# A change to a kernel

A Trainium2 kernel in raw Bass. Each change is traced through the code before it is run; then its result is given, and at the end why.

## The inputs

The reference program's inputs, by name, type and shape:

~~~text
x: float32 [6250, 128]
src: int32 [200000]
dst: int32 [200000]
L0_gnn_W1: float32 [256, 128]
L0_gnn_b1: float32 [128]
L0_gnn_W2: float32 [128, 1]
L0_gnn_b2: float32 [1]
L0_gnn_Wl: float32 [128, 128]
L0_gnn_bl: float32 [128]
L1_gnn_W1: float32 [128, 128]
L1_gnn_b1: float32 [128]
L1_gnn_R1: float32 [128, 128]
L1_gnn_W2: float32 [128, 128]
L1_gnn_b2: float32 [128]
L1_gnn_R2: float32 [128, 128]
~~~

## The kernel

This version passes the check below. Parts that the changes do not touch are left out, as marked.

~~~python
import numpy as np
from contextlib import ExitStack
import concourse.bass as bass
from concourse import mybir
from concourse.alu_op_type import AluOpType as ALU
F32 = mybir.dt.float32
BF16 = mybir.dt.bfloat16
I32 = mybir.dt.int32
U8 = mybir.dt.uint8
I16 = mybir.dt.int16
F8 = mybir.dt.float8e4
ACT = mybir.ActivationFunctionType
# ... lines 13 to 17 left out
TILES = -(-NODES // P)
# ... lines 19 to 60 left out
CAP_BY_RANK = ((25, 16, 15, 14) + (13,) * 2 + (12,) * 3 + (11,) * 4 + (10,) * 5 + (9,) * 6 + (8,) * 6 + (7,) * 5
# ... lines 62 to 65 left out
CAP = tuple(CAP_BY_RANK[rank_of_place(u)] for u in range(TILES))
CAP_ALL = sum(CAP)
FIRST = tuple(sum(CAP[0:u]) for u in range(TILES))
HOT_CAP = (11, 9, 8, 8, 7, 7, 7)
HOTS = RANGES
CAP_LEFT = tuple(HOT_CAP[u // RANGE] if u % RANGE == 0 else CAP[u] for u in range(TILES))
WCOLS = RCOLS + P
assert WCOLS == 2 * BANK and len(HOT_CAP) == HOTS and all(CAP_LEFT[u] <= CAP[u] for u in range(TILES))
TINY = 1e-30
assert max(CAP) <= NEAR
# ... lines 76 to 90 left out
def gnn(nc, x_in, src_in, dst_in, w1_in, b1_in, w2_in, b2_in, wl_in, bl_in,
# ... lines 92 to 109 left out
    with ExitStack() as whole:
# ... lines 111 to 684 left out
        with ExitStack() as ctx:
# ... lines 686 to 772 left out
            def _(dve):
# ... lines 774 to 847 left out
                for u in range(TILES):
                    own.did(dve.memset(cap[:, u:u + 1], float(CAP[u])))
# ... lines 850 to 899 left out
        with ExitStack() as ctx:
            sb, ps, sem = tensors(ctx)
            at = sb("l_at", [P, 1])
# ... lines 903 to 922 left out
            def _(dve):
                def body(t, blocks, before):
                    base = t * 2 + before * 6 + 1
                    dve.wait_ge(v_did, base)
                    dve.tensor_copy(at[:, :], row_info[:, bass.ds(t, 1), 0]).then_inc(v_did, 1)
                    dve.tensor_copy(left[:, :], row_info[:, bass.ds(t, 1), 1]).then_inc(v_did, 1)
                    with dve.Fori(0, blocks) as b:
# ... lines 930 to 932 left out
                        dve.tensor_scalar(where[:, :], at[:, :], float(EDGES_PAD - BLOCK), None,
                                          ALU.min).then_inc(v_did, 1)
                        dve.wait_ge(v_did, done + 1)
                        dve.sem_inc(where_made, 1)
                        dve.tensor_scalar(at[:, :], at[:, :], float(BLOCK), None, ALU.add).then_inc(v_did, 1)
                        dve.tensor_scalar(valid[:, :], iota_block[:, :], left[:, :], None,
                                          ALU.is_lt).then_inc(v_did, 1)
                        dve.wait_ge(v_did, done + 3)
                        dve.tensor_scalar(left[:, :], left[:, :], float(-BLOCK), None,
                                          ALU.add).then_inc(v_did, 1)
                        dve.wait_ge(block_fetched, n * 16 + 16)
                        dve.scalar_tensor_tensor(shifted[:, :], fetched[:, :], float(-ZERO_ROW), valid[:, :],
                                                 ALU.add, ALU.mult).then_inc(v_did, 1)
                        dve.wait_ge(v_did, done + 5)
                        dve.wait_ge(block_written, n * 32 + 1)
                        dve.tensor_scalar(laid[:, :], shifted[:, :], float(ZERO_ROW), None,
                                          ALU.add).then_inc(v_did, 1)
                        dve.wait_ge(v_did, done + 6)
                        dve.sem_inc(block_laid, 1)
                with is_slow(dve):
                    dve.sem_inc(v_did, 1)
                    dve.sem_inc(block_laid, 1)
                    tile_loop(dve, body)
            @block.gpsimd
            def _(pool):
                def body(t, blocks, before):
                    with pool.Fori(0, blocks) as b:
                        n = before + b
                        pool.wait_ge(where_made, n + 1)
                        pool.wait_ge(block_laid, n + 1)
                        turn(pool, turns)
                        pool.indirect_dma_start(fetched[:, :], None, nbrs,
                                                bass.IndirectOffsetOnAxis(where[:, 0:1], 0)
                                                ).then_inc(block_fetched, 16)
                with is_slow(pool):
                    tile_loop(pool, body)
            @block.sync
            def _(sp):
                def body(t, blocks, before):
                    first = tile_value(sp, G_OFF, t, SLOTS_MAX // GROUP - BLOCK // GROUP)
                    with sp.Fori(0, blocks) as b:
                        n = before + b
                        sp.wait_ge(block_written, n * 32 + 1)
                        turn(sp, turns)
                        sp.wait_ge(block_laid, n + 2)
                        at_group = nc.s_assert_within(
                            first + b * (BLOCK // GROUP), 0, (SLOTS_MAX - BLOCK) // GROUP,
                            skip_runtime_bounds_check_because="SLOTS_MAX bounds all tiles' slots")
                        sp.dma_start(slots[:, bass.ds(at_group * GROUP, BLOCK)],
                                     laid[:, :]).then_inc(block_written, 16)
                        sp.dma_start(slot_tile[:, bass.ds(at_group, BLOCK // GROUP)],
                                     tile_ids[0:1, bass.ds(t, 1), :].squeeze(1)).then_inc(block_written, 16)
                with is_slow(sp):
                    sp.sem_inc(block_written, 1)
                    tile_loop(sp, body)
                    total = tile_value(sp, B_OFF, LTILES - 1, BLOCKS_MAX)
                    sp.wait_ge(block_written, total * 32 + 33)
                    turn(sp, turns)
        SELECTS = RANGES * TILES
        CHUNK = RANGE
        CHUNKS_OF = TILES // CHUNK
        AT_END = SELECTS
        def allowed_at(caps, g, ahead):
            return g * SELECTS // sum(caps) - ahead
        def ring_places(caps, tiles, ring, flows):
            places, recent, at = [], [], 0
            for n in range(tiles):
                size = caps[n % TILES]
                if at + size > ring:
                    at = 0
                under = [m for m, first, end in recent if first < at + size and at < end]
                recent = [r for r in recent if not (r[1] < at + size and at < r[2])] + [(n, at, at + size)]
                places.append((at, max(under + [n - flows]) + 1))
                at += size
            return places
        def landed_counts(caps, tiles, flows):
            sums, counts = [0] * flows, []
            for n in range(tiles):
                sums[n % flows] += 16 * caps[n % TILES]
                counts.append(sums[n % flows])
            return counts
# ... lines 1014 to 1023 stand in the diff
        FOURS = TILES // COLS * COLS
        MASK_AT = ((1, 4, 6), (3, 7, 9))
        whole_mask = ExitStack()
        mask_r = whole_mask.enter_context(nc.sbuf_tensor("mask_r", [P, TILES, TILES], F32))
        with nc.cleanup_on_exit(), ExitStack() as ctx:
            sb, ps, _ = tensors(ctx)
            sem = nc.alloc_semaphore
            own_b = sb("a_own_b", [P, TILES + 1, D])
            minus_bt = sb("a_minus_bt", [P, NODES_PAD])
            source = [sb(f"a_source{e}", [P, CHUNK, D]) for e in range(2)]
            parts = sb("a_parts", [P, TILES, 3, D], BF16)
            pick_row = [sb(f"a_pick_row{e}", [P, WCOLS], BF16) for e in range(A_PICKS)]
            choice = [sb(f"a_choice{e}", [P, CHUNK, WCOLS], F8) for e in range(3)]
            hidden = [sb(f"a_hidden{e}", [P, RCOLS]) for e in range(A_HIDDEN)]
            mask_t = sb("a_mask_t", [P, RCOLS])
            ring = sb("a_ring", [P, A_RING, D])
            value = sb("a_value", [P, CAP_ALL])
            same = sb("a_same", [P, CAP_ALL + 1])
            inner = sb("a_inner", [P, CAP_ALL])
            run = sb("a_run", [P, CAP_ALL])
            to_node = sb("a_to_node", [P, CAP_ALL])
            spare = sb("a_spare", [P, CAP_ALL])
            cell = sb("a_cell", [P, CAP_ALL], I32)
            row_at = sb("a_row_at", [P, TILES], I32)
            far_rows = sb("a_far_rows", [P, GROUP, D])
            far_slots = sb("a_far_slots", [P, GROUP], I32)
            far_tile = sb("a_far_tile", [1, 1], I32)
            far_logit = sb("a_far_logit", [P, GROUP])
            far_value = sb("a_far_value", [P, GROUP])
            far_cell = sb("a_far_cell", [P, GROUP], I32)
            w2_col = sb("a_w2_col", [P, 2 * WIDTH - 1])
            minus_w2 = sb("a_minus_w2", [P, P])
            w2_row = sb("a_w2_row", [P, D])
            b2 = sb("a_b2", [P, 1])
            wide = [ps(f"a_wide{q}", [P, 2 * BANK]) for q in range(2)]
            logits = ps("a_logits", [P, 2 * BANK])
            turned = ps("a_turned", [P, HEAD, D])
            mask_turned = ps("a_mask_turned", [P, HEAD, P])
            w2_clear = sem("a_w2_clear")
            own_loaded = [sem(f"a_own_loaded{a}") for a in range(RANGES)]
            own_turned = sem("a_own_turned")
            bt_made = sem("a_bt_made")
            source_loaded = [sem(f"a_source_loaded{e}") for e in range(2)]
            rest_made = sem("a_rest_made")
            parts_made = sem("a_parts_made")
            pick_loaded = [sem(f"a_pick_loaded{e}") for e in range(A_PICKS)]
            choice_made = sem("a_choice_made")
            choice_stored = [sem(f"a_choice_stored{e}") for e in range(3)]
            selected = sem("a_selected")
            taken = sem("a_taken")
            dotted = sem("a_dotted")
            masks_made = sem("a_masks_made")
            masks_turned = sem("a_masks_turned")
            masks_copied = sem("a_masks_copied")
            landed = [sem(f"a_landed{f}") for f in range(A_FLOWS)]
            rows_did = sem("a_rows_did")
            cells_did = sem("a_cells_did")
            logit_made = sem("a_logit_made")
            weight_made = sem("a_weight_made")
            value_made = sem("a_value_made")
            cells_stored = sem("a_cells_stored")
            slots_laid = sem("a_slots_laid")
            far_loaded = sem("a_far_loaded")
            far_gathered = [sem(f"a_far_gathered{e}") for e in range(2)]
            far_used = sem("a_far_used")
            far_did = sem("a_far_did")
            far_logits_made = sem("a_far_logits_made")
            far_weighed = sem("a_far_weighed")
            far_valued = sem("a_far_valued")
            far_added = [sem(f"a_far_added{e}") for e in range(2)]
            block = ctx.enter_context(nc.Block())
            @block.sync
            def _(sp):
                def load_source(c):
                    if c >= 2:
                        sp.wait_ge(parts_made, 3 * (c - 1))
                    sp.dma_start(source[c % 2][:, :, :],
                                 table_a[c * RCOLS:(c + 1) * RCOLS, :].rearrange("(t p) f -> p t f", p=P)
                                 ).then_inc(source_loaded[c % 2], 16)
                def store_choice(m):
                    a, c, e = m // CHUNKS_OF, m % CHUNKS_OF, m % 3
                    sp.wait_ge(choice_made, CHUNK * (m + 1))
                    sp.dma_start(chosen[a, :, c * CHUNK:(c + 1) * CHUNK, :],
                                 choice[e][:, :, :].bitcast(U8)).then_inc(choice_stored[e], 16)
                def lay_slots(t):
                    if t:
                        sp.wait_ge(slots_laid, 32 * t)
                    first = sp.value_load(tile_info[0:1, QUICK_OFF + t:QUICK_OFF + t + 1], min_val=0,
                                          max_val=SPARE_GROUP)
                    sp.dma_start(slots[:, bass.ds(first * GROUP, NEAR - CAP[t])], near[:, t, CAP[t]:NEAR]
                                 ).then_inc(slots_laid, 16)
                    sp.dma_start(slot_tile[:, bass.ds(first, BLOCK // GROUP)], tile_ids[0:1, t, :]
                                 ).then_inc(slots_laid, 16)
                def lay_left(i):
                    sp.wait_ge(slots_laid, 32 * (TILES + i))
                    first = sp.value_load(tile_info[0:1, HOT_OFF + i:HOT_OFF + i + 1], min_val=0,
                                          max_val=SPARE_GROUP)
                    sp.dma_start(slots[:, bass.ds(first * GROUP, NEAR - HOT_CAP[i])],
                                 near_left[:, i, HOT_CAP[i]:NEAR]).then_inc(slots_laid, 16)
                    sp.dma_start(slot_tile[:, bass.ds(first, BLOCK // GROUP)], tile_ids[0:1, i * RANGE, :]
                                 ).then_inc(slots_laid, 16)
                def load_own(a):
                    sp.dma_start(own_b[:, a * RANGE:(a + 1) * RANGE, :], rows_by_rank[a, :, :, OWN_B_AT:OWN_H_AT]
                                 ).then_inc(own_loaded[a], 16)
                load_source(0)
                load_own(0)
                load_source(1)
                for a in range(1, RANGES):
                    load_own(a)
                sp.wait_ge(w2_clear, 1)
                sp.dma_start(w2_col[:, WIDTH - 1:WIDTH], w2_in).then_inc(w_loaded, 16)
                sp.dma_start(w2_row[:, :], bc(w2_in.rearrange("k o -> o k"), [P, D])).then_inc(w_loaded, 16)
                sp.dma_start(b2[:, :], bc(b2_in.rearrange("(o n) -> o n", o=1), [P, 1])).then_inc(w_loaded, 16)
                for m in range(RANGES * CHUNKS_OF):
                    if m + 2 < CHUNKS_OF:
                        load_source(m + 2)
                    store_choice(m)
                    if m < TILES:
                        lay_slots(m)
                for i in range(HOTS):
                    lay_left(i)
                bodies = bodies_of(sp)
                sp.wait_ge(slots_laid, 32 * (TILES + HOTS))
                with sp.Fori(0, bodies) as j:
                    sp.wait_ge(far_used, j + 1)
                    turn(sp, turns)
                    sp.dma_start(far_slots[:, :], slots[:, bass.ds(j * GROUP, GROUP)]).then_inc(far_loaded, 16)
                    sp.dma_start(far_tile[:, :], slot_tile[:, bass.ds(j, 1)]).then_inc(far_loaded, 16)
                for e in range(3):
                    sp.wait_ge(choice_stored[e], len(range(e, RANGES * CHUNKS_OF, 3)) * 16)
            @block.gpsimd
            def _(pool):
                def gather_tile(u):
                    at, after = A_PLACES[u]
                    if after > 0:
# ... lines 1159 to 1166 stand in the diff
                def store_tile(u):
                    pool.wait_ge(value_made, u + 1)
                    for j in range(FIRST[u], FIRST[u] + CAP[u]):
                        pool.indirect_dma_start(mask_cells, bass.IndirectOffsetOnAxis(cell[:, j:j + 1], 0),
                                                value[:, j:j + 1], None).then_inc(cells_stored, 16)
                for u in range(TILES + A_BEHIND):
                    if u < TILES:
                        gather_tile(u)
                    if u >= A_BEHIND:
                        store_tile(u - A_BEHIND)
                bodies = bodies_of(pool)
                pool.sem_inc(far_used, 1)
                with pool.Fori(0, bodies) as j:
                    pool.wait_ge(far_loaded, j * 32 + 32)
                    turn(pool, turns)
                    for s in range(GROUP):
                        pool.indirect_dma_start(far_rows[:, s, :], None, table_a,
                                                bass.IndirectOffsetOnAxis(far_slots[:, s:s + 1], 0)
                                                ).then_inc(far_gathered[s % 2], 16)
                    pool.wait_ge(far_valued, j + 1)
                    pool.wait_ge(cells_stored, CAP_ALL * 16)
                    turn(pool, turns)
                    for s in range(GROUP):
                        pool.indirect_dma_start(mask_cells, bass.IndirectOffsetOnAxis(far_cell[:, s:s + 1], 0),
                                                far_value[:, s:s + 1], None, compute_op=ALU.add
                                                ).then_inc(far_added[s % 2], 16)
                        pool.wait_ge(far_added[s % 2], j * 32 + (16 + s // 2 * 16))
                        turn(pool, turns)
                    pool.sem_inc(far_used, 1)
            @block.scalar
            def _(act):
                def load_pick(n):
                    a, s, e = n // TILES, n % TILES, n % A_PICKS
                    if n >= A_PICKS:
                        act.wait_ge(choice_made, n - A_PICKS + 1)
                    act.dma_start(pick_row[e][:, :], bc(picks[s:s + 1, a * WCOLS:(a + 1) * WCOLS], [P, WCOLS])
                                  ).then_inc(pick_loaded[e], 16)
                def convert(c, m):
                    if m == 0:
                        act.wait_ge(source_loaded[c % 2], (c // 2 + 1) * 16)
                    else:
                        act.wait_ge(rest_made, 2 * c + m)
                    act.copy(parts[:, c * CHUNK:(c + 1) * CHUNK, m, :], source[c % 2][:, :, :]).then_inc(parts_made, 1)
                def negate_own(a, h, first, count):
                    u = a * RANGE + first
                    act.wait_ge(own_turned, 2 * a + h + 1)
                    act.mul(minus_bt[:, u * P:(u + count) * P], turned[:, 0:count, :].rearrange("p c m -> p (c m)"),
                            -1.0).then_inc(bt_made, 1)
                def make_masks(a):
                    act.wait_ge(dotted, (a + 1) * TILES)
                    if a:
                        act.wait_ge(masks_turned, 2 * a)
                    act.activation(mask_t[:, :], logits[:, 0:RCOLS], ACT.Sigmoid, bias=b2[:, :]).then_inc(masks_made, 1)
                def weigh_tile(u):
                    mine = slice(FIRST[u], FIRST[u] + CAP[u])
                    act.wait_ge(logit_made, u + 1)
                    act.activation(value[:, mine], value[:, mine], ACT.Sigmoid, bias=b2[:, :]
                                   ).then_inc(weight_made, 1)
                for n in range(A_PICKS):
                    load_pick(n)
                for half in HALVES:
                    negate_own(0, *half)
                for m in range(3):
                    convert(0, m)
                act.wait_ge(w_loaded, (3 + 3) * 16)
                for n in range(SELECTS):
                    a, s = n // TILES, n % TILES
                    c, m = s // CHUNK + 1, s % CHUNK
                    if a == 0 and c < CHUNKS_OF and m in (0, 2, 4):
                        convert(c, m // 2)
                    if n + A_PICKS < SELECTS:
                        load_pick(n + A_PICKS)
                    if a < RANGES - 1 and s in TURN_AT:
                        negate_own(a + 1, *HALVES[TURN_AT.index(s)])
                    if a and s == 2:
                        make_masks(a - 1)
                    for u in range(TILES):
                        if n == WEIGHED_AT[u] + 1:
                            weigh_tile(u)
                for u in range(TILES):
                    if WEIGHED_AT[u] + 1 >= SELECTS:
# ... lines 1248 to 1256 left out
            def _(pe):
# ... lines 1258 to 1264 left out
                def select(n):
                    a, s, q, e = n // TILES, n % TILES, n % 2, n // CHUNK % 3
                    if a == 0 and s % CHUNK == 0:
                        pe.wait_ge(parts_made, 3 * (s // CHUNK + 1))
                    pe.wait_ge(choice_made, n + 1)
                    if n >= 2:
                        pe.wait_ge(taken, n - 1)
                    for part in range(3):
                        for lo_c, hi_c in ((0, BANK), (BANK, RCOLS)):
                            last = pe.matmul(wide[q][:, lo_c:hi_c], parts[:, s, part, :],
                                             choice[e][:, s % CHUNK, lo_c:hi_c], start=(part == 0),
# ... lines 1276 to 1284 left out
                def dot(a, first, count):
                    pe.wait_ge(taken, a * TILES + first + count)
# ... lines 1287 to 1307 left out
                for n in range(SELECTS):
# ... lines 1309 to 1318 left out
                    for half, at in zip(HALVES, MASK_AT):
                        if a and s == at[1]:
# ... lines 1321 to 1325 left out
            def _(dve):
                rows = Count(dve, rows_did)
                cells = Count(dve, cells_did)
                def split(c, m):
                    dve.wait_ge(parts_made, 3 * c + m + 1)
                    dve.tensor_tensor(source[c % 2][:, :, :], source[c % 2][:, :, :],
                                      parts[:, c * CHUNK:(c + 1) * CHUNK, m, :], ALU.subtract).then_inc(rest_made, 1)
                def compare(n):
                    m, s = n // CHUNK, n % CHUNK
                    dve.wait_ge(pick_loaded[n % A_PICKS], (n // A_PICKS + 1) * 16)
                    if s == 0 and m >= 3:
                        dve.wait_ge(selected, CHUNK * (m - 2))
                        dve.wait_ge(choice_stored[m % 3], m // 3 * 16)
                    dve.tensor_scalar(choice[m % 3][:, s, :], pick_row[n % A_PICKS][:, :], one_up[:, :], None,
                                      ALU.is_equal, saturate=False).then_inc(choice_made, 1)
                def take(n):
                    a, s = n // TILES, n % TILES
                    dve.wait_ge(selected, n + 1)
                    if s == 0:
                        dve.wait_ge(bt_made, 2 * a + 2)
                    if n >= A_HIDDEN:
                        dve.wait_ge(dotted, n - A_HIDDEN + 1)
                    dve.tensor_tensor(hidden[n % A_HIDDEN][:, :], wide[n % 2][:, 0:RCOLS],
                                      minus_bt[:, a * RCOLS:(a + 1) * RCOLS], ALU.max).then_inc(taken, 1)
                def copy_masks(a, h, first, count):
                    u = a * RANGE + first
                    dve.wait_ge(masks_turned, 2 * a + h + 1)
                    by_four = mask_turned[:, 0:count, :].rearrange("p c (g r) -> p c r g", r=WIDTH)
                    for g in range(COLS):
                        dve.tensor_scalar(mask_r[:, u:u + count, 0:FOURS].rearrange("p c (r g) -> p c r g", g=COLS)[:, :, :, g],
                                          by_four[:, :, 0:FOURS // COLS, g], TINY, None, ALU.max)
                    dve.tensor_scalar(mask_r[:, u:u + count, FOURS:TILES], mask_turned[:, 0:count, FOURS // COLS:FOURS // COLS + 1],
                                      TINY, None, ALU.max).then_inc(masks_copied, 1)
                def find_cells():
                    cells.did(dve.memset(inner[:, :], 1.0))
                    cells.did(dve.memset(same[:, :], 0.0))
                    cells.did(dve.tensor_scalar(row_at[:, :], node_i[:, :], PITCH_BITS, None,
                                                ALU.logical_shift_left))
                    for u in range(TILES):
                        mine = slice(FIRST[u], FIRST[u] + CAP[u])
                        cells.did(dve.tensor_copy(to_node[:, mine], near[:, u, 0:CAP[u]]))
                        cells.did(dve.tensor_scalar(spare[:, mine], iota_block[:, 0:CAP[u]], float(ZERO_ROW + 1), None,
                                                    ALU.add))
                    cells.wait()
                    for u in range(TILES):
                        cells.did(dve.memset(inner[:, FIRST[u] + CAP[u] - 1:FIRST[u] + CAP[u]], 0.0))
                    cells.wait()
                    cells.did(dve.tensor_tensor(same[:, 1:CAP_ALL], to_node[:, 0:CAP_ALL - 1], to_node[:, 1:CAP_ALL],
                                                ALU.is_equal))
                    cells.wait()
                    cells.did(dve.tensor_tensor(same[:, 1:CAP_ALL + 1], same[:, 1:CAP_ALL + 1], inner[:, :], ALU.mult))
                    cells.wait()
                    cells.did(dve.tensor_tensor_scan(run[:, :], same[:, 0:CAP_ALL], bc(ones[:, 0:1], [P, CAP_ALL]),
                                                     0.0, ALU.mult, ALU.add))
                    cells.did(dve.tensor_scalar(inner[:, :], same[:, 1:CAP_ALL + 1], -1.0, 1.0, ALU.mult, ALU.add))
                    cells.did(dve.tensor_tensor(to_node[:, :], to_node[:, :], spare[:, :], ALU.subtract))
                    cells.wait()
                    cells.did(dve.scalar_tensor_tensor(to_node[:, :], to_node[:, :], fast[:, :], inner[:, :], ALU.mult,
                                                       ALU.mult))
                    cells.wait()
                    cells.did(dve.tensor_tensor(cell[:, :], to_node[:, :], spare[:, :], ALU.add))
                    cells.wait()
                    for u in range(TILES):
                        mine = slice(FIRST[u], FIRST[u] + CAP[u])
                        cells.did(dve.tensor_tensor(cell[:, mine], cell[:, mine],
                                                    bc(row_at[:, u:u + 1], [P, CAP[u]]), ALU.bitwise_or))
                    cells.wait()
                def weigh_tile(u):
                    at, size = A_PLACES[u][0], CAP[u]
                    full, mine = [P, size, D], ring[:, at:at + size, :]
                    dve.wait_ge(landed[u % A_FLOWS], A_LANDED[u])
                    if u % RANGE == 0:
                        dve.wait_ge(own_loaded[u // RANGE], 16)
                    rows.did(dve.tensor_tensor(mine, mine, bc(own_b[:, u:u + 1, :], full), ALU.add))
                    rows.wait()
                    rows.did(dve.scalar_tensor_tensor(mine, mine, 0.0, bc(w2_row[:, :].unsqueeze(1), full),
                                                      ALU.max, ALU.mult))
                    rows.wait()
                    dve.tensor_reduce(value[:, FIRST[u]:FIRST[u] + size], mine, AX.X, ALU.add).then_inc(logit_made, 1)
                def value_tile(u):
                    mine = slice(FIRST[u], FIRST[u] + CAP[u])
                    dve.wait_ge(weight_made, u + 1)
                    dve.scalar_tensor_tensor(value[:, mine], value[:, mine], TINY, run[:, mine], ALU.max, ALU.mult
                                             ).then_inc(value_made, 1)
                dve.memset(w2_col[:, :], 0.0).then_inc(w2_clear, 1)
                split(0, 0)
                for n in range(3):
                    compare(n)
                split(0, 1)
                dve.wait_ge(w_loaded, (3 + 3) * 16)
                dve.tensor_scalar(minus_w2[:, :], bc(w2_col[:, WIDTH - 1:WIDTH], [P, P]), -1.0, None, ALU.mult
                                  ).then_inc(w2_clear, 1)
                for n in range(SELECTS):
                    a, s = n // TILES, n % TILES
                    if n + 3 < SELECTS:
                        compare(n + 3)
                    take(n)
# ... lines 1423 to 1429 stand in the diff
                            copy_masks(a - 1, *half)
                    for u in range(TILES):
                        if n == WEIGHED_AT[u]:
                            weigh_tile(u)
                        if n == VALUED_AT[u]:
                            value_tile(u)
                for u in range(TILES):
                    if WEIGHED_AT[u] == AT_END:
                        weigh_tile(u)
                for u in range(TILES):
                    if VALUED_AT[u] == AT_END:
                        value_tile(u)
                for half in HALVES:
                    copy_masks(RANGES - 1, *half)
                bodies = bodies_of(dve)
                dve.sem_inc(far_did, 1)
                with dve.Fori(0, bodies) as j:
                    did = j * 4 + 1
                    dve.wait_ge(far_loaded, j * 32 + 32)
                    turn(dve, turns)
                    tile = dve.value_load(far_tile[0:1, 0:1], min_val=0, max_val=TILES - 1)
                    for e in range(2):
                        dve.wait_ge(far_gathered[e], j * 32 + 32)
                    dve.wait_ge(far_did, did)
                    full = [P, GROUP, D]
                    dve.tensor_tensor(far_rows[:, :, :], far_rows[:, :, :], bc(own_b[:, bass.ds(tile, 1), :], full),
                                      ALU.add).then_inc(far_did, 1)
                    dve.tensor_tensor(far_cell[:, :], far_slots[:, :],
                                      bc(row_at[:, bass.ds(tile, 1)], [P, GROUP]), ALU.bitwise_or
                                      ).then_inc(far_did, 1)
                    dve.wait_ge(far_did, did + 2)
                    turn(dve, turns)
                    dve.scalar_tensor_tensor(far_rows[:, :, :], far_rows[:, :, :], 0.0,
                                             bc(w2_row[:, :].unsqueeze(1), full), ALU.max, ALU.mult
                                             ).then_inc(far_did, 1)
                    dve.wait_ge(far_did, did + 3)
                    turn(dve, turns)
                    dve.tensor_reduce(far_logit[:, :], far_rows[:, :, :], AX.X, ALU.add).then_inc(far_did, 1)
                    dve.wait_ge(far_did, did + 4)
                    dve.sem_inc(far_logits_made, 1)
                    dve.wait_ge(far_weighed, j + 1)
                    turn(dve, turns)
                    dve.tensor_scalar(far_value[:, :], far_value[:, :], TINY, None, ALU.max).then_inc(far_valued, 1)
        BLOCKS = SELECTS
        M_RING = 8
        SCALED = 6
        AHEAD = 4
        FIN_AT = (3, 5, 8, 14)
        ROWS_AT = 24
        ROWS_STORED = 16 * RANGE
        PILED = tuple(u for u in range(TILES) if u % 3 != 2)
        STRAIGHT = tuple(u for u in range(TILES) if u not in PILED)
        def piled_by(k):
            return k // TILES * len(PILED) + sum(u <= k % TILES for u in PILED)
        with ExitStack() as ctx:
            sb, ps, sem = tensors(ctx)
            h_row = sb("b_h_row", [P, TILES, D])
            pick_f = sb("b_pick_f", [P, TILES, TILES])
            onehot = [sb(f"b_onehot{e}", [P, SCALED, P], BF16) for e in range(3)]
            mass = [sb(f"b_mass{e}", [P, RANGE, P]) for e in range(M_RING)]
            flat = [mass[e][:, :, :].rearrange("p c m -> p (c m)") for e in range(M_RING)]
            pile = [sb(f"b_pile{e}", [P, RCOLS]) for e in range(2)]
            h_t = [sb(f"b_h_t{e}", [P, RCOLS]) for e in range(2)]
            xh = [sb(f"b_xh{e}", [P, RANGE, 2 * D]) for e in range(2)]
            x = [xh[e][:, :, 0:D] for e in range(2)]
            h1 = [xh[e][:, :, D:2 * D] for e in range(2)]
            per_mask = sb("b_per_mask", [P, RCOLS])
            half = sb("b_half", [P, RCOLS])
            emb_t = sb("b_emb_t", [P, RCOLS])
            wl = sb("b_wl", [P, D])
            bl = sb("b_bl", [1, D])
            stats = sb("b_stats", [P, RANGE, 6])
            mean = sb("b_mean", [P, RANGE])
            spread = sb("b_spread", [P, RANGE])
            rstd = sb("b_rstd", [P, RANGE])
            agg = [ps(f"b_agg{e}", [P, 2 * BANK]) for e in range(2)]
            totals = [ps(f"b_totals{e}", [P, 2 * BANK]) for e in range(2)]
            product = [agg[e][:, :].rearrange("p (c m) -> p c m", m=D) for e in range(2)]
            rows_loaded = [sem(f"b_rows_loaded{a}") for a in range(RANGES)]
            mass_loaded = [sem(f"b_mass_loaded{e}") for e in range(M_RING)]
# ... lines 1510 to 1747 left out
        LEFT_FIRST = tuple(sum(CAP_LEFT[0:u]) for u in range(TILES))
# ... lines 1749 to 1755 left out
        PLACES, LANDED = (ring_places(CAP_LEFT, LAYERS * TILES, RING, FLOWS),
                          landed_counts(CAP_LEFT, LAYERS * TILES, FLOWS))
        REDUCED_AT = tuple(reduced_at(CAP_LEFT, u, LAG) for u in range(TILES))
        def halved_sizes(size):
# ... lines 1760 to 1763 left out
            return tuple(sizes)
        HALVED = tuple(halved_sizes(CAP_LEFT[u]) for u in range(TILES))
        def halved_at():
            places, end = [], 0
            for u in range(TILES):
# ... lines 1769 to 1772 left out
                places.append(tuple(n if n < SELECTS - 1 else AT_END for n in mine))
            return tuple(places)
        HALVED_AT = halved_at()
        STAGED_AT = tuple(HALVED_AT[a * RANGE + RANGE - 1][-1] for a in range(RANGES))
        assert all(at + 4 * STEP < (a + 1) * TILES + OWN_AT[0] for a, at in enumerate(STAGED_AT[0:RANGES - 1]))
        assert REDUCED_AT[FAR_TILES - 1] <= FAR_AT < STAGED_AT[0]
        assert sum(CAP_LEFT[0:FAR_TILES]) <= RING and REDUCED_AT[RANGES * RANGE - TAIL - 1] <= AT_END
        assert all(at + 5 * STEP < SELECTS for at in STAGED_AT[0:RANGES - 1]) and STAGED_AT[RANGES - 1] == AT_END
        with ExitStack() as ctx:
# ... lines 1782 to 1791 left out
            source = [sb(f"c_source{e}", [P, CHUNK, D]) for e in range(2)]
            parts = sb("c_parts", [P, TILES, 3, D], BF16)
            choice = [sb(f"c_choice{e}", [P, CHUNK, WCOLS], F8) for e in range(3)]
# ... lines 1795 to 1817 left out
            taken = sem("c_taken")
# ... lines 1819 to 1845 left out
            def _(sp):
# ... lines 1847 to 1851 left out
                def load_choice(n):
                    a, c, e = n // CHUNKS_OF % RANGES, n % CHUNKS_OF, n % 3
                    if n >= 3:
                        sp.wait_ge(selected, CHUNK * (n - 2))
                    sp.dma_start(choice[e][:, :, :].bitcast(U8),
                                 chosen[a, :, c * CHUNK:(c + 1) * CHUNK, :]).then_inc(choice_loaded[e], 16)
# ... lines 1858 to 1863 left out
                def load_source(layer, c):
# ... lines 1865 to 1867 left out
                    sp.dma_start(source[i % 2][:, :, :],
                                 table1[layer % 2][c * CHUNK * P:(c + 1) * CHUNK * P, :].rearrange(
# ... lines 1870 to 1902 left out
            def _(pool):
                def node_of(u):
                    return bass.IndirectOffsetOnAxis(row_info[:, u, 2:3], 0)
                def gather_tile(layer, u):
                    n = layer * TILES + u
                    at, after = PLACES[n]
# ... lines 1909 to 1911 left out
                    for j in range(CAP_LEFT[u]):
                        g = LEFT_FIRST[u] + j
                        if g >= FREE and g % 2 == 0:
                            pool.wait_ge(taken, layer * SELECTS + allowed_at(CAP_LEFT, g, AHEAD_BY))
                        pool.indirect_dma_start(ring[:, at + j, :], None, table1[layer % 2],
# ... lines 1917 to 1954 left out
            def _(act):
                def convert(layer, c, m):
# ... lines 1957 to 1961 left out
                    act.copy(parts[:, c * CHUNK:(c + 1) * CHUNK, m, :], source[i % 2][:, :, :]).then_inc(parts_made, 1)
# ... lines 1963 to 1983 left out
                for layer in range(LAYERS):
                    for m in range(3):
                        convert(layer, 0, m)
                    for n in range(TILES):
                        c, m = n // CHUNK + 1, n % CHUNK
# ... lines 1989 to 2006 left out
            def _(pe):
# ... lines 2008 to 2016 left out
                def select(layer, n):
                    a, s = n // TILES, n % TILES
                    no, m = layer * SELECTS + n, (layer * SELECTS + n) // CHUNK
                    q, e = no % 3, m % 3
                    if a == 0 and s % CHUNK == 0:
                        pe.wait_ge(parts_made, 3 * (layer * CHUNKS_OF + s // CHUNK + 1))
                    if s % CHUNK == 0:
                        pe.wait_ge(choice_loaded[e], (m // 3 + 1) * 16)
                    if no >= 3:
                        pe.wait_ge(taken, no - 2)
                    for part in range(3):
                        for lo_c, hi_c in ((0, BANK), (BANK, WCOLS)):
                            last = pe.matmul(wide[q][:, lo_c:hi_c], parts[:, s, part, :],
                                             choice[e][:, s % CHUNK, lo_c:hi_c], start=(part == 0),
# ... lines 2031 to 2068 left out
                for layer in range(LAYERS):
                    for n in range(SELECTS):
# ... lines 2071 to 2089 left out
            def _(dve):
                def split(layer, c, m):
                    i = layer * CHUNKS_OF + c
                    dve.wait_ge(parts_made, 3 * i + m + 1)
                    dve.tensor_tensor(source[i % 2][:, :, :], source[i % 2][:, :, :],
                                      parts[:, c * CHUNK:(c + 1) * CHUNK, m, :], ALU.subtract).then_inc(rest_made, 1)
                def take(layer, n):
                    no, s = layer * SELECTS + n, n % TILES
                    side, found = (even, odd)[s % 2], wide[no % 3][:, 0:WCOLS]
                    dve.wait_ge(selected, no + 1)
                    if s < 2:
                        if s == 0 and no:
                            dve.wait_ge(merged, no // TILES)
                        dve.tensor_copy(side[:, :], found).then_inc(taken, 1)
                    else:
                        dve.wait_ge(taken, no - 1)
                        dve.tensor_tensor(side[:, :], side[:, :], found, ALU.max).then_inc(taken, 1)
                def merge(layer, a):
                    no = range_no(layer, a)
                    dve.wait_ge(taken, (no + 1) * TILES)
# ... lines 2110 to 2119 left out
                def reduce(layer, u, step):
                    n, no = layer * TILES + u, range_no(layer, u // RANGE)
                    at, _ = PLACES[n]
# ... lines 2123 to 2128 left out
                    lower, upper = ring[:, at:at + half, :], ring[:, at + size - half:at + size, :]
# ... lines 2130 to 2181 left out
                for layer in range(LAYERS):
# ... lines 2183 to 2187 left out
                    for n in range(SELECTS):
                        a, s = n // TILES, n % TILES
                        take(layer, n)
                        c = s // CHUNK + 1
                        if a == 0 and c < CHUNKS_OF and s % CHUNK in (0, 2):
                            split(layer, c, s % CHUNK // 2)
# ... lines 2194 to 2213 left out
                    for u in range(TILES):
                        for step in range(len(HALVED[u])):
                            if HALVED_AT[u][step] == AT_END and u < TILES - TAIL:
# ... lines 2217 to 2219 left out
                    for u in range(TILES - TAIL, TILES):
                        assert REDUCED_AT[u] == AT_END or u < TILES - 1
                        for step in range(len(HALVED[u])):
                            if HALVED_AT[u][step] == AT_END:
# ... lines 2224 to 2244 left out
~~~

## The check

Each version is built for the chip and then run in the instruction-level simulator with its race detector on. The run must end, and the outputs must be finite and agree with the reference within bounds. A version can fail by a data race, a semaphore race, a deadlock, NaN or inf, wrong values, a read of memory that it has not written, or a refusal by the build. The simulator fills memory that was never written with NaN and refuses most reads of bytes that still belong to an earlier tile.

## Change 1, to the kernel above

~~~diff
--- before.py
+++ after.py
@@ -1014,10 +1014,12 @@
         def reduced_at(caps, u, lag):
             n = -(-sum(caps[0:u + 1]) * SELECTS // sum(caps)) + lag
             return n if n < SELECTS - 1 else AT_END
-        A_RING, A_FLOWS, A_LAG, A_BEHIND, A_PICKS = 38, 10, 5, 5, 6
+        A_RING, A_FLOWS, A_EARLY, A_BEHIND, A_PICKS = 38, 10, 16, 5, 6
         A_PLACES, A_LANDED = ring_places(CAP, TILES, A_RING, A_FLOWS), landed_counts(CAP, TILES, A_FLOWS)
-        WEIGHED_AT = tuple(reduced_at(CAP, u, A_LAG) for u in range(TILES))
-        VALUED_AT = tuple(at + 3 if at + 3 < SELECTS else AT_END for at in WEIGHED_AT)
+        A_FIRST, A_AHEAD = 4, 30
+        WEIGHED_AT = tuple(max(reduced_at(CAP, u, -A_EARLY), A_FIRST + u) for u in range(TILES))
+        CELLS_AT = WEIGHED_AT[1] + 1
+        VALUED_AT = tuple(max(at + 3, CELLS_AT) if at + 3 < SELECTS else AT_END for at in WEIGHED_AT)
         TURN_AT = (5, 10)
         COLS, A_HIDDEN = 4, 5
         WIDTH = P // COLS
@@ -1159,8 +1161,8 @@
                         pool.wait_ge(logit_made, after)
                     for j in range(CAP[u]):
                         g = FIRST[u] + j
-                        if g >= A_RING and g % 2 == 0:
-                            pool.wait_ge(taken, allowed_at(CAP, g, 0))
+                        if g > A_RING and g % 2 == 0:
+                            pool.wait_ge(taken, allowed_at(CAP, g, A_AHEAD))
                         pool.indirect_dma_start(ring[:, at + j, :], None, table_a,
                                                 bass.IndirectOffsetOnAxis(near[:, u, j:j + 1], 0)
                                                 ).then_inc(landed[u % A_FLOWS], 16)
@@ -1423,7 +1425,7 @@
                     c = s // CHUNK + 1
                     if a == 0 and c < CHUNKS_OF and s % CHUNK in (0, 2):
                         split(c, s % CHUNK // 2)
-                    if n == CHUNK:
+                    if n == CELLS_AT:
                         find_cells()
                     for half, at in zip(HALVES, MASK_AT):
                         if a and s == at[2]:
~~~

### Trace

1. The hunks in order.
 - Hunk 1 drops `A_LAG`, adds `A_EARLY` = 16, `A_FIRST, A_AHEAD = 4, 30`, and redefines `WEIGHED_AT`, `CELLS_AT` and `VALUED_AT`. These place `weigh_tile`, `find_cells` and `value_tile` in the Vector loop, and `weigh_tile` in the Scalar loop.
 - Hunk 2 alters the gather's pacing on `taken` from `g >= A_RING` with no lead to `g > A_RING` with a lead of 30. It touches writes to `ring` and `landed`.
 - Hunk 3 moves `find_cells()` from `n == CHUNK` to `n == CELLS_AT`. It touches `cell`, `run`, `same`, `inner`, `to_node`, `spare` and `row_at`.

2. The numbers. `len(HOT_CAP) == HOTS` gives RANGES = 7. WCOLS = RCOLS + 128 = 2 * BANK, with 512 fp32 per bank, so RCOLS = 896 and RANGE = CHUNK = 7. TILES is 49: `copy_masks` leaves one column past FOURS, and the loops use 7 ranges of 7. SELECTS = 343 and AT_END = 343. The printed ranks sum to 70+26+36+44+50+54+48+35 = 363 over 35 tiles. The other 14 ranks are not printed; if ranks fall from 7, they add at most 84, so CAP_ALL is at most about 447. Call it S.

3. Can the new pacing value go negative? `allowed_at` gives `g * SELECTS // S - 30`. The first even g above 38 is 40. 40 * 343 = 13720, which divided by 447 is 30, so the wait is for 0 or slightly more. At g = 38 the value could be as low as 13034 // 447 - 30 = -1, and `g > A_RING` skips it. A negative value at 40 would need S above 457. Under the falling order of ranks this does not occur; the tail of the tuple is left out.

4. Does the weaker pacing leave ring rows unprotected? The rows do not rest on the wait on `taken`, which counts `hidden` writes. The guard is `pool.wait_ge(logit_made, after)`, where `after` is one past the newest tile whose range overlaps, or past n - 10. `logit_made` is incremented by the `tensor_reduce` that reads the ring rows last, and the two in-place operations before it are closed by `rows.wait()`. Trial: with caps 25 and then 16, the second tile would end at 41 > 38, so it goes to row 0, `under = [0]`, and it waits for `logit_made` 1. A tile whose overlap record was dropped was already waited for by an earlier gather on the same queue, because that wait precedes everything later in Pool's program. The rows stay guarded by `after`.

5. Can a landed count be met by a different tile's DMAs? Tile u uses `landed[u % 10]`, and tile u + 10 waits for at least `logit_made` u + 1, which follows tile u's wait on `landed`. So only one tile per flow is outstanding. The DMA page asks for a semaphore per in-flight slot, since engine completions of two DMAs can mix. Here the consumer waits for the full sum of all the tile's DMAs, with nothing later on that semaphore, so mixing inside a tile does no harm.

6. Now the new positions. `reduced_at(CAP, u, -16)` is ceil(end_u * 343 / S) - 16, at most 327 for u = 48, and the floor is 4 + u, at most 52. So WEIGHED_AT runs from at least 4 up to 327, strictly rising because both arguments of `max` rise (a slot is at least about 0.77 of a step, and a tile has several). AT_END is reached by no tile. VALUED_AT is at most 330, also never AT_END. Each tile is weighed and valued exactly once inside the loop, and Scalar's `n == WEIGHED_AT[u] + 1` is at most 328. The tail loops simply find nothing.

7. Question: does Vector at step WEIGHED_AT[u] wait for a gather that Pool holds back for a later `taken`? The last gather of tile u needs at most (end_u - 1) * 343 // S - 30. When `weigh_tile(u)` is reached, `take(n)` has been issued, so `taken` reaches n + 1 >= ceil(end_u * 343 / S) - 15. That exceeds the need by about 15. For a middle tile with end_u * 343 / S = 170: weighed at 154, `taken` 155, need at most 140. For the last: weighed at 327, need at most 312. The lead of 30 exceeds the earliness of 16, so no cycle lies there.

8. Pool also stops in `store_tile`. Before `gather_tile(u)` it has run `store_tile(u - 6)`, which waits for `value_made` u - 5. Vector must issue `value_tile(u - 6)` before `weigh_tile(u)`. VALUED_AT[u-6] is max(WEIGHED_AT[u-6] + 3, CELLS_AT). Strict rise over six tiles gives WEIGHED_AT[u] >= WEIGHED_AT[u-6] + 6, and CELLS_AT = WEIGHED_AT[1] + 1 <= WEIGHED_AT[2]. For u = 6: with the floor values, weigh 0 at 4, value 0 at 7, weigh 6 at 10. That holds, with three steps of room.

9. Scalar's side. `value_tile(u)` waits for `weight_made` u + 1, given at Scalar step WEIGHED_AT[u] + 1. Vector is at least two steps further, because of the + 3 kept inside `max`. To get there Scalar passes `load_pick(n + 6)`, needing `choice_made` n + 1, which `compare(n + 3)` gave three steps earlier. It passes `make_masks(a - 1)` at s == 2, needing `dotted` a * 49; Vector two steps on, at a * 49 + 4, already waited in `take` for `dotted` n - 4 = a * 49. It passes `convert`, whose `rest_made` comes from `split` at Vector steps 0 and 2 of a chunk, ahead of Scalar steps 2 and 4. `negate_own` at s = 5 or 10 waits for `own_turned` from the Tensor engine, whose step is left out. The distance from Scalar to Vector is at least the old one, + 1 against + 3; beyond that, only the alignment to s differs. For instance WEIGHED_AT 4 puts Scalar's weighing at step 5 and Vector's valuing at 7 or later. By then `take(7)` has waited for `selected` 8, so the Tensor engine is past its eighth select.

10. Does a value need the cells before they are made? `store_tile` reads `cell` and `value_tile` reads `run`. `find_cells` runs at CELLS_AT, printed above the loop over u in the same step, and VALUED_AT is never below CELLS_AT. The function ends with `cells.wait()`, and the scan into `run` is followed by further `cells.wait()` calls, so Vector's own read after write is fenced, which the Vector page demands. `value_made` then carries that order to Pool. Both counts rise in order of u: VALUED_AT does not fall, and equal steps go by ascending u.

11. Inputs of the earlier weighing: `w2_row` and `b2` are covered by `w_loaded` 96, awaited by Vector and Scalar before their loops. `own_b` is covered by `own_loaded[u // RANGE]` at u % 7 == 0, whose loads sit before any store in the sync queue. `near`, `node_i`, `iota_block` and `fast` come from earlier blocks, as before. Stores to `mask_cells` may begin sooner; no printed line of this block clears or reads that tensor before them, and any clearing in an earlier block is left out.

12. Leftover names: `A_LAG` appears in no other printed line. No buffer grows, and no operand changes shape or engine.

13. Weighing up: the riskiest new access is Pool's earlier overwrite of `ring` rows, closed by `pool.wait_ge(logit_made, after)`. The riskiest wait is Vector's earlier `landed`, closed by the lead 30 against 16 and by `store_tile` lagging six tiles. What remains open is the hidden Tensor-engine schedule and the hidden tail of CAP. The forecast is that this version should pass.

Verdict before the run: it passes the check (chance of passing: 86 in 100).

### Result

The version passed the check. It also gave the right result on a Trainium2 chip.

## Why change 1 passed

A near version deadlocked:

~~~text
DeadlockException: Deadlock detected!
simulate(): machine quiescent with 42 timeline(s) still parked — deadlock:
  core 0 I-10780: parked on SemWait { wait: SyncWait { sync_type: semaphore, id: 179, ant_name: Some("a_logit_made"), wait_mode: sem_ge_imm, wait_value: Some(3), wait_reg: None }, receive_overhead_ns: 8 }
  core 0 I-11850: parked on SemWait { wait: SyncWait { sync_type: semaphore, id: 162, ant_name: Some("a_taken"), wait_mode: sem_ge_imm, wait_value: Some(24), wait_reg: None }, receive_overhead_ns: 29 }
[cut]
~~~

From that version to this one:

~~~diff
--- before.py
+++ after.py
@@ -1017,5 +1017,5 @@
         A_RING, A_FLOWS, A_EARLY, A_BEHIND, A_PICKS = 38, 10, 16, 5, 6
         A_PLACES, A_LANDED = ring_places(CAP, TILES, A_RING, A_FLOWS), landed_counts(CAP, TILES, A_FLOWS)
-        A_FIRST = 4
+        A_FIRST, A_AHEAD = 4, 30
         WEIGHED_AT = tuple(max(reduced_at(CAP, u, -A_EARLY), A_FIRST + u) for u in range(TILES))
         CELLS_AT = WEIGHED_AT[1] + 1
@@ -1162,6 +1162,6 @@
                     for j in range(CAP[u]):
                         g = FIRST[u] + j
-                        if g >= A_RING and g % 2 == 0:
-                            pool.wait_ge(taken, allowed_at(CAP, g, 0))
+                        if g > A_RING and g % 2 == 0:
+                            pool.wait_ge(taken, allowed_at(CAP, g, A_AHEAD))
                         pool.indirect_dma_start(ring[:, at + j, :], None, table_a,
                                                 bass.IndirectOffsetOnAxis(near[:, u, j:j + 1], 0)
~~~

The pass holds because the Pool queue's lead exceeds the Vector queue's earliness. `weigh_tile(u)` now runs up to 16 steps before tile u's share of the loop, and its `landed` wait needs every gather of that tile. Those gathers sit behind `pool.wait_ge(taken, allowed_at(CAP, g, A_AHEAD))`. With `A_AHEAD` 30, the last gather asks for at least 14 less than what `taken` already holds at that step.

The near version has the same `A_EARLY` but a lead of 0. The second parked wait, `a_taken` at 24, is likely the Tensor queue's `pe.wait_ge(taken, a * TILES + first + count)` in `dot(0, 20, 4)`, after `select(24)`. The first, `a_logit_made` at 3, is likely Scalar's `weigh_tile(2)`. Vector would then stand in its own `weigh_tile(2)` at step 22, with `taken` at 23, waiting for rows to land. With CAP_ALL at most about 447, Pool's first guarded gather, g = 38, asked for at least 38 * 343 // 447 = 29, which Vector could reach only after that weighing. The Pool and Vector entries are likely among the timelines cut from the message. The rule comes from the code: a queue cannot pass an unmet wait, so the two waits closed a cycle. The row reuse itself stays guarded by `pool.wait_ge(logit_made, after)`.

The trace in hindsight. The forecast was right. Step 7 decided it: it set the lead of 30 against the earliness of 16 and so named the cycle that the near version entered; the room of about 15 in its middle trip recounts correctly (155 against 140). Step 8 closed the second possible cycle, through `store_tile`.

Steps 2, 3 and 6 rest on the unprinted end of `CAP_BY_RANK`, and step 9 on the unprinted Tensor schedule. The pass shows that no fault came of these in the tested run, and the chip run gave the right result. Step 9 does not mention the `masks_turned` wait in `make_masks`, which the pass also settles for that run.

To carry over. When a consumer is moved earlier in a loop whose own progress count paces the producer, check that the producer's lead in that count exceeds the shift. Check separately that buffer reuse is guarded by the last reader's semaphore, as `logit_made` does here.
